# A change to a kernel

A Trainium2 kernel in raw Bass for eight cores. Each change is traced through the code before it is run; then its result is given, and at the end why.

## The inputs

From the reference program:

~~~python
kernel_name = 'mk_macaron_d1_jaxref_1024_57edb3'
def setup_inputs(seed: int = 0):
    np.random.seed(seed)
    _w = jnp.asarray
    def _L0_attn_setup():
        import jax, jax.numpy as jnp
        import numpy as np
        MAX_DIST = 8
        GUIDANCE_WEIGHT = 0.4
        EPS_MAG = 1e-06
        EPS_COS = 1e-08
        EPS_WSUM = 1e-08
        key = jax.random.key(seed)
        k1, k2 = jax.random.split(key)
        embeddings = jax.random.normal(k1, (4, 2048, 1024), dtype=jnp.float32)
        guidance_trajectories = jax.random.normal(k2, (512, 1024), dtype=jnp.float32)
        return {'embeddings': embeddings, 'guidance_trajectories': guidance_trajectories}
    _L0_attn_in = _L0_attn_setup()
    def _L0_ffn_setup():
        import jax, jax.numpy as jnp
        import numpy as np
        EPS = 1e-08
        def _ternary_linear(x, w):
            alpha = jnp.mean(jnp.abs(w))
            w_t = jnp.sign(w) * (jnp.abs(w) > 0.5 * alpha).astype(w.dtype)
            w_q = w + jax.lax.stop_gradient(w_t - w)
            d = x.shape[-1]
            rms = jnp.sqrt(jnp.sum(x * x, axis=-1, keepdims=True)) / jnp.sqrt(jnp.asarray(d, x.dtype))
            x_norm = x / (rms + EPS)
            return jnp.einsum('bsd,fd->bsf', x_norm, w_q)
        key = jax.random.key(seed)
        k1, k2, k3 = jax.random.split(key, 3)
        d_model, d_ff = (1024, 4096)
        B, S = (4, 4096)
        x = jax.random.normal(k1, (B, S, d_model), dtype=jnp.float32)
        w_up = jax.random.normal(k2, (d_ff, d_model), dtype=jnp.float32) * 0.02
        w_down = jax.random.normal(k3, (d_model, d_ff), dtype=jnp.float32) * 0.02
        return {'x': x, 'w_up': w_up, 'w_down': w_down}
    _L0_ffn_in = _L0_ffn_setup()
    _d = {
        "L0_attn_embeddings": _L0_attn_in["embeddings"],
        "L0_attn_guidance_trajectories": _L0_attn_in["guidance_trajectories"],
        "L0_ffn_w_up": _L0_ffn_in["w_up"],
        "L0_ffn_w_down": _L0_ffn_in["w_down"],
    }
    _x0 = _d["L0_attn_embeddings"]
    _d["L0_attn_embeddings"] = jax.random.normal(jax.random.fold_in(jax.random.key(seed), 1), (8, 4096, 1024), dtype=_x0.dtype)
    del _x0
    return _d
~~~

## The kernel

This version passes the check below. Parts that the changes do not touch are left out, as marked.

~~~python
import numpy as np
import concourse.bass as bass
import concourse.mybir as mybir
from concourse.bass_utils import run_bass_kernel_spmd
F32 = mybir.dt.float32
BF16 = mybir.dt.bfloat16
FP8 = mybir.dt.float8e4
AF = mybir.ActivationFunctionType
ALU = mybir.AluOpType
AX = mybir.AxisListType
S, D, G, F = 4096, 1024, 512, 4096
NCORE = 8
B = 256
DT, FT, GT = D // 128, F // 128, G // 128
NP = FT // 2
NQ = DT // 2
def wait(e, sem, value):
    if value > 0:
        e.wait_ge(sem, value)
def build(T=S):
    NB = T // B
    nc = bass.Bass("TRN2", target_bir_lowering=False)
    x_hbm = nc.dram_tensor("xT", [D, T], F32, kind="ExternalInput").ap()
    out_hbm = nc.dram_tensor("out", [D, T], F32, kind="ExternalOutput").ap()
    guid_hbm = nc.dram_tensor("guid", [G, D], F32, kind="ExternalInput").ap()
    guidT_hbm = nc.dram_tensor("guidT", [D, G], F32, kind="ExternalInput").ap()
    wup_hbm = nc.dram_tensor("wupP", [8 * 128, 4096], F32, kind="ExternalInput").ap()
    wdn_hbm = nc.dram_tensor("wdnP", [8 * 128, 4096], F32, kind="ExternalInput").ap()
    x_blk = x_hbm.rearrange("(t p) n -> p t n", p=128)
    out_blk = out_hbm.rearrange("(t p) n -> p t n", p=128)
    ARENA = 212544
    base, _ = nc.bump_sbuf(ARENA)
    off = [0]
    offs = {}
    def sb(name, cols, dtype, at=None):
        nbytes = cols * mybir.dt.size(dtype)
        if at is None:
            off[0] = (off[0] + 31) // 32 * 32
            at = off[0]
            off[0] += nbytes
        offs[name] = at
        return nc.alloc_sbuf_tensor_at(name, [128, cols], dtype, offset=base + at).ap()
    def tiles(ap, n):
        return ap.rearrange("p (t n) -> p t n", t=n)
    w8u = tiles(sb("w8u", DT * F, FP8), DT)
    w8d = tiles(sb("w8d", FT * D, FP8), DT)
    gsTf = sb("gsT", DT * G, F32)
    gsT = tiles(gsTf, DT)
    gd = tiles(sb("gd", GT * D, F32), GT)
    xn_h = sb("xn_h", DT * B, BF16)
    xn_l = sb("xn_l", DT * B, BF16)
    g_h = tiles(sb("g_h", FT * B, BF16), FT)
    g_l = tiles(sb("g_l", FT * B, BF16), FT)
    X = [sb(f"X{i}", DT * B, F32) for i in range(2)]
    cb = sb("cb", DT * B, F32)
    sq = sb("sq", DT * B, F32)
    dl = sb("dl", DT * B, F32)
    QTf = sb("QT", GT * B, F32, at=offs["dl"])
    QT = tiles(QTf, GT)
    YW = B + 8
    lnf = sb("ln", DT * YW, F32)
    ln = tiles(lnf, DT)
    P = [sb(f"P{i}", G, F32) for i in range(2)]
    gsq = sb("gsq", DT * G, F32, at=offs["gd"])
    tern = sb("tern", 4096, FP8, at=offs["P0"])
    junk = tiles(sb("junk", 8 * 512, BF16, at=offs["ln"]), 8)
    acc = sb("acc", 2 * B, F32)
    sA = sb("sA", B, F32)
    sB = sb("sB", B, F32)
    g32 = [sb(f"g32_{i}", 2 * B, F32) for i in range(2)]
    fA = sb("fA", B, F32)
    fB = sb("fB", B, F32)
    sS = sb("sS", B, F32)
    mg = sb("mg", B, F32)
    t2w = sb("t2w", YW, F32)
# ... lines 76 to 92 left out
    cols = {n: sb(n, 2, F32) for n in ("mgc", "t2c", "imc", "anc", "rc", "mx", "nb", "sm", "be")}
    assert off[0] <= ARENA, f"SBUF over budget: {off[0]}"
    UP_AT = [offs["g_h"], offs["g_l"], offs["gsT"], offs["gd"], offs["X0"], offs["sq"],
             offs["w8d"], offs["w8d"] + 16384]
    assert offs["X1"] == offs["X0"] + 8192 and offs["dl"] == offs["sq"] + 8192
    up = [sb(f"up{i}", 4096, F32, at=at) for i, at in enumerate(UP_AT)]
    dn = [sb(f"dn{i}", 4096, F32, at=UP_AT[2 + i]) for i in range(4)]
    SUMS = [4, 5, 0, 6, 1, 7, 2, 3]
    bank = [nc.alloc_psum_tensor(f"bank{i}", [128, 512], F32).ap() for i in range(8)]
    M, O, ST, SIM, IB = bank[0:2], bank[2:4], bank[4], bank[5:7], bank[7]
    NC = 135
    INF = [IB, SIM[0], SIM[1], IB]
    FIRST = 29
    def sem(name):
        return nc.alloc_semaphore(name)
    s_const, s_band = sem("constants_made"), sem("bands_masked")
    s_wu = [sem(f"wup_piece_{i}") for i in range(8)]
    s_wd = [sem(f"wdn_piece_{i}") for i in range(8)]
    s_wr = {i: sem(f"wdn_piece_again_{i}") for i in range(4, 8)}
    s_guid, s_guidT = sem("guid_loaded"), sem("guidT_loaded")
    s_cb, s_res = sem("x_loaded_for_norm"), [sem(f"x_loaded_residual_{i}") for i in range(2)]
    s_out = [sem(f"out_stored_{i}") for i in range(2)]
    s_ramp, s_abs, s_absd = sem("ramps_scaled"), sem("wup_abs_sums"), sem("wdn_abs_sums")
    s_absh = sem("wup_last_abs_sums")
    s_th, s_thp, s_tu, s_td = sem("threshold_steps"), sem("threshold_spread"), sem("wup_ternary"), sem("wdn_ternary")
    s_gsq, s_gt, s_gn, s_grt, s_gi, s_gs = (sem("guid_squares"), sem("guid_square_tree"), sem("guid_norms_pe"),
                                           sem("guid_norm_root"), sem("guid_inverse"), sem("guid_scaled"))
    s_mm1, s_mm2, s_ssq = sem("first_matmul_pair"), sem("second_matmul_pair"), sem("gelu_square_sums")
    s_gelu, s_gsqr, s_rt = sem("gelu_pair"), sem("gelu_squared_pair"), sem("gelu_rms_root")
    s_hi, s_lo, s_acc = sem("gelu_high_pair"), sem("gelu_low_pair"), sem("gelu_square_added")
    s_sc, s_evm, s_x = sem("out_scale_steps"), sem("out_scaled_pair"), sem("residual_added_pair")
    s_xn, s_xh, s_xl = sem("rows_normalised"), sem("rows_high"), sem("rows_low")
    s_t1, s_m1, s_c1, s_q1, s_u1, s_v1, s_r1, s_a1 = (
        sem("n1_row_tree"), sem("n1_mean_pe"), sem("n1_centred"), sem("n1_squared"), sem("n1_square_tree"),
        sem("n1_var_pe"), sem("n1_roots"), sem("n1_scale_steps"))
    s_t2, s_m2, s_c2, s_q2, s_u2, s_v2, s_r2, s_a2 = (
        sem("n2_row_tree"), sem("n2_mean_pe"), sem("n2_centred"), sem("n2_squared"), sem("n2_square_tree"),
        sem("n2_var_pe"), sem("n2_roots"), sem("n2_scale_steps"))
    s_ta, s_ma, s_ca, s_qa, s_ua, s_va, s_ra, s_aa = (
        sem("na_row_tree"), sem("na_mean_pe"), sem("na_centred"), sem("na_squared"), sem("na_square_tree"),
        sem("na_var_pe"), sem("na_root"), sem("na_scale"))
    s_ln, s_lnc, s_dl, s_dq, s_ud, s_mag = (sem("ln_rows"), sem("ln_carried"), sem("steps_taken"),
                                           sem("steps_squared"), sem("step_square_tree"), sem("magnitudes_pe"))
    s_mr, s_th2 = sem("magnitude_roots"), sem("magnitude_tanh")
    s_tk = sem("tanh_carried")
    s_al, s_cc, s_y, s_yc, s_u, s_iw = (sem("alpha_steps"), sem("column_steps"), sem("weighted_steps"),
                                        sem("weighted_carried"), sem("window_sums"), sem("weight_sums"))
    s_sim, s_mx, s_nb, s_exp, s_rs, s_be, s_bd = (sem("sims_tile"), sem("sims_max"), sem("sims_bias"), sem("exp_tile"),
                                                  sem("exp_inverse"), sem("beta"), sem("band_scaled"))
    s_qt, s_qe, s_qf, s_inf, s_ie, s_iv = (sem("q_tile"), sem("q_evacuated"), sem("q_carried"), sem("influence_pair"),
                                          sem("influence_steps"), sem("attention_added"))
    def f1(b):
        return 0 if b == 0 else 2 * b - 1
    def f2(b):
        return 2 * b + 2 if b < NB - 1 else 2 * NB - 1
    def pairs(x):
        return x.rearrange("p (t n) -> p t n", t=2)
    def wide(x, n):
        return x.unsqueeze(1).to_broadcast([128, n, B])
    def sync_prog(e):
        def rows(w, g):
            return w[g * 128:(g + 1) * 128, :]
# ... lines 155 to 168 left out
        e.wait_ge(s_td, 6)
        e.dma_start(out=tiles(X[0], DT), in_=x_blk[:, :, 0:B]).then_inc(s_res[0], 16)
        for g in (6, 7):
            e.wait_ge(s_td, 2 * (g - 2) + 2)
            e.dma_start(out=dn[g - 6], in_=rows(wdn_hbm, g)).then_inc(s_wr[g], 16)
        e.wait_ge(s_td, 14)
        e.dma_start(out=gsT, in_=guidT_hbm.rearrange("(t p) g -> p t g", p=128)).then_inc(s_guidT, 16)
        e.wait_ge(s_td, 16)
        e.wait_ge(s_gs, 1)
        e.dma_start(out=gd, in_=guid_hbm.rearrange("(t p) d -> p t d", p=128)).then_inc(s_guid, 16)
        for i in range(0, NB):
            if i + 1 < NB:
                b = i + 1
                if b >= 2:
                    e.wait_ge(s_out[b % 2], 16 * (b // 2))
                e.dma_start(out=tiles(X[b % 2], DT),
                            in_=x_blk[:, :, b * B:(b + 1) * B]).then_inc(s_res[b % 2], 16)
            if i + 2 < NB:
                b = i + 2
                e.wait_ge(s_xl, f1(b - 1) + 1)
                e.dma_start(out=tiles(cb, DT), in_=x_blk[:, :, b * B:(b + 1) * B]).then_inc(s_cb, 16)
            if i >= 0:
                e.wait_ge(s_x, 4 * f2(i) + 4)
                e.dma_start(out=out_blk[:, :, i * B:(i + 1) * B], in_=tiles(X[i % 2], DT)).then_inc(s_out[i % 2], 16)
        for k in range(2):
            e.wait_ge(s_out[k], 16 * ((NB + 1 - k) // 2))
    def gpsimd_prog(e):
        e.memset(ones, 1.0 / D).then_inc(s_const, 1)
        e.memset(eps5, 1e-5).then_inc(s_const, 1)
        e.memset(tiny, 1e-30).then_inc(s_const, 1)
        e.iota(bandC, pattern=[[-1, 128]], base=7, channel_multiplier=1,
               allow_small_or_imprecise_dtypes=True).then_inc(s_const, 1)
        e.iota(bandP, pattern=[[-1, 8]], base=-121, channel_multiplier=1,
               allow_small_or_imprecise_dtypes=True).then_inc(s_const, 1)
        e.iota(j8, pattern=[[0, 8]], base=-1, channel_multiplier=1,
               allow_small_or_imprecise_dtypes=True).then_inc(s_const, 1)
        e.iota(s8, pattern=[[1, 8]], base=-1, channel_multiplier=0,
               allow_small_or_imprecise_dtypes=True).then_inc(s_const, 1)
        e.wait_ge(s_ramp, 3)
        e.affine_select(out=bandC, in_=bandC, pattern=[[-1, 128]], compare_op=ALU.is_ge, fill=0.0,
# ... lines 209 to 224 left out
    def vector_prog(e):
# ... lines 226 to 247 left out
        def threshold(k, n):
            e.tensor_reduce(thr[:, 0:1], wsum[:, 64 * k:64 * k + 64], AX.X, ALU.add).then_inc(s_th, 1)
            e.wait_ge(s_thp, k + 1)
            e.tensor_scalar_mul(thr[:, 1:2], ST[:, 0:1], 0.5 * D / float(F * D)).then_inc(s_th, 1)
            e.wait_ge(s_th, n + 2)
            e.tensor_scalar_mul(thr[:, 2:3], thr[:, 1:2], -1.0).then_inc(s_th, 1)
            e.wait_ge(s_th, n + 3)
        def ternary(g, src, dst, done):
            if g:
                e.wait_ge(done, 2 * g)
            e.tensor_scalar(tern, src, thr[:, 2:3], None, ALU.is_lt, saturate=False).then_inc(done, 1)
            e.wait_ge(done, 2 * g + 1)
            n_t = dst.shape[1]
            e.scalar_tensor_tensor(dst, tiles(src, n_t), thr[:, 1:2], tiles(tern, n_t),
                                   ALU.is_gt, ALU.subtract, saturate=False).then_inc(done, 1)
        def ternary_up(g):
            ternary(g, up[g], w8u[:, :, g * 512:(g + 1) * 512], s_tu)
        def ternary_down(t):
            if t == 0:
                e.wait_ge(s_tu, 16)
            if t >= 4:
                e.wait_ge(s_wr[t], 16)
            ternary(t, dn[t if t < 4 else t % 2], w8d[:, t:t + 1, :], s_td)
        def abs_sum(g):
            n = 4 if g == 7 else 8
            e.wait_ge(s_wu[g], 16)
            e.tensor_reduce(wsum[:, 8 * g:8 * g + n], tiles(up[g][:, 0:512 * n], n), AX.X, ALU.add,
                            apply_absolute_value=True).then_inc(s_abs, 1)
        def tree(dst, src, done, n):
            e.tensor_add(dst[:, 0:4 * B], src[:, 0:4 * B], src[:, 4 * B:8 * B]).then_inc(done, 1)
            e.wait_ge(done, n + 1)
            e.tensor_add(dst[:, 0:2 * B], dst[:, 0:2 * B], dst[:, 2 * B:4 * B]).then_inc(done, 1)
            e.wait_ge(done, n + 2)
            e.tensor_add(dst[:, 0:B], dst[:, 0:B], dst[:, B:2 * B]).then_inc(done, 1)
        def scale_rows(c, scale, s_scale, v):
            e.wait_ge(s_scale, v)
            e.tensor_mul(tiles(c, DT), tiles(c, DT), wide(scale, DT)).then_inc(s_xn, 1)
        def split_rows(f, c):
            e.wait_ge(s_xn, f + 1)
            wait(e, s_mm1, 16 * f)
            e.tensor_copy(xn_h, c).then_inc(s_xh, 1)
            e.wait_ge(s_xh, f + 1)
            e.tensor_sub(xn_l, c, xn_h).then_inc(s_xl, 1)
        def rms_scale(a, b, s_root, s_a, n):
            e.wait_ge(s_root, n + 2)
            e.scalar_tensor_tensor(a, b, 1e-8, a, ALU.mult, ALU.add).then_inc(s_a, 1)
            e.wait_ge(s_a, n + 1)
            e.reciprocal(a, a).then_inc(s_a, 1)
        def ffn_pair(f, p):
            k = 16 * f + p
            g = g32[p % 2]
            e.wait_ge(s_gelu, k + 1)
            gh = g_h[:, 2 * p:2 * p + 2, :]
            gl = g_l[:, 2 * p:2 * p + 2, :]
            e.wait_ge(s_hi, k + 1)
            e.tensor_sub(gl, pairs(g), gh).then_inc(s_lo, 1)
            e.wait_ge(s_gsqr, k + 1)
            if p == 0:
                wait(e, s_ssq, f)
                e.tensor_copy(acc, g).then_inc(s_acc, 1)
            else:
                e.wait_ge(s_acc, k)
                e.tensor_add(acc, acc, g).then_inc(s_acc, 1)
        def ffn_scale(f):
            e.wait_ge(s_rt, f + 1)
            wait(e, s_x, 4 * f)
            e.tensor_scalar_add(sS, sS, 2e-8).then_inc(s_sc, 1)
            e.wait_ge(s_sc, 2 * f + 1)
            e.reciprocal(sS, sS).then_inc(s_sc, 1)
        def ffn_out(f, q, x, res):
            e.wait_ge(s_mm2, 4 * f + q + 1)
            if q == 0:
                e.wait_ge(s_sc, 2 * f + 2)
                if res is not None:
                    e.wait_ge(*res)
            o = O[q % 2]
            e.tensor_mul(pairs(o), pairs(o), wide(sS, 2)).then_inc(s_evm, 1)
            e.wait_ge(s_evm, 4 * f + q + 1)
            xs = x[:, 2 * q * B:(2 * q + 2) * B]
            e.tensor_add(xs, o, xs).then_inc(s_x, 1)
        def n1_mean(b):
            e.wait_ge(s_cb, 16 * (b + 1))
            if b >= 2:
                e.wait_ge(s_u, 8 * (b - 1))
            if b == 2:
                e.wait_ge(s_ie, FIRST)
            wait(e, s_v1, b)
            if b == 1:
                e.wait_ge(s_absd, 64)
            tree(lnf, cb, s_t1, 3 * b)
        def n1_centre(b):
            e.wait_ge(s_m1, b + 1)
            m = (SIM[0] if b >= 2 else ST)[:, 0:B]
            e.tensor_sub(tiles(cb, DT), tiles(cb, DT), wide(m, DT)).then_inc(s_c1, 1)
        def n1_var(b):
            e.wait_ge(s_q1, b + 1)
            tree(lnf, lnf, s_u1, 3 * b)
        def n1_scale(b):
            rms_scale(fA, fB, s_r1, s_a1, 2 * b)
            scale_rows(cb, fA, s_a1, 2 * b + 2)
        def n1_rows(b):
            split_rows(f1(b), cb)
        def n2_mean(b):
            e.wait_ge(s_iv, 4 * b + 4)
            tree(sq, X[b % 2], s_t2, 3 * b)
        def n2_centre(b):
            e.wait_ge(s_m2, b + 1)
            e.wait_ge(s_inf, 4 * b + 4)
            e.tensor_sub(tiles(dl, DT), tiles(X[b % 2], DT), wide(ST[:, 0:B], DT)).then_inc(s_c2, 1)
        def n2_var(b):
            e.wait_ge(s_q2, b + 1)
            tree(sq, sq, s_u2, 3 * b)
        def n2_rows(b):
            rms_scale(sA, sB, s_r2, s_a2, 2 * b)
            scale_rows(dl, sA, s_a2, 2 * b + 2)
            split_rows(f2(b), dl)
        def na_mean(b):
            e.wait_ge(s_x, 4 * f1(b) + 4)
            wait(e, s_v2, b)
            tree(sq, X[b % 2], s_ta, 3 * b)
        def na_centre(b):
            e.wait_ge(s_ma, b + 1)
            e.wait_ge(s_v1, min(b + 2, NB))
            e.tensor_sub(ln[:, :, 1:B + 1], tiles(X[b % 2], DT), wide(ST[:, 0:B], DT)).then_inc(s_ca, 1)
        def na_var(b):
            e.wait_ge(s_qa, b + 1)
            tree(sq, sq, s_ua, 3 * b)
        def na_scale(b):
            e.wait_ge(s_ra, b + 1)
            e.reciprocal(sB, sB).then_inc(s_aa, 1)
        def na_rows(b):
            e.wait_ge(s_aa, b + 1)
            e.tensor_mul(ln[:, :, 1:B + 1], ln[:, :, 1:B + 1], wide(sB, DT)).then_inc(s_ln, 1)
        def na_steps(b):
            e.wait_ge(s_ln, b + 1)
            before = lnc.unsqueeze(2) if b else ln[:, :, 1:2]
            e.tensor_copy(ln[:, :, 0:1], before).then_inc(s_lnc, 1)
            e.wait_ge(s_lnc, 2 * b + 1)
            e.tensor_copy(lnc.unsqueeze(2), ln[:, :, B:B + 1]).then_inc(s_lnc, 1)
            e.tensor_sub(tiles(dl, DT), ln[:, :, 1:B + 1], ln[:, :, 0:B]).then_inc(s_dl, 1)
        def na_mag(b):
            e.wait_ge(s_dq, b + 1)
            tree(sq, sq, s_ud, 3 * b)
        def at_alpha(b):
            e.wait_ge(s_mr, 2 * b + 1)
            e.reciprocal(al, mg).then_inc(s_al, 1)
            e.wait_ge(s_th2, 2 * b + 1)
            e.wait_ge(s_al, 3 * b + 1)
            e.tensor_mul(al, al, t2w[:, 7:B + 7]).then_inc(s_al, 1)
            e.wait_ge(s_al, 3 * b + 2)
            e.scalar_tensor_tensor(al, mg, 1e-6, al, ALU.is_gt, ALU.mult).then_inc(s_al, 1)
        def at_columns(b):
            c, n = cols, 6 * b
            e.wait_ge(s_mr, 2 * b + 2)
            e.reciprocal(c["imc"], c["mgc"]).then_inc(s_cc, 1)
            e.wait_ge(s_cc, n + 1)
            e.tensor_mul(c["anc"], c["mgc"], c["imc"]).then_inc(s_cc, 1)
            e.wait_ge(s_cc, n + 2)
            e.tensor_scalar(c["anc"], c["anc"], 1e-8, 0.5, ALU.max, ALU.mult).then_inc(s_cc, 1)
            e.wait_ge(s_cc, n + 3)
            e.reciprocal(c["anc"], c["anc"]).then_inc(s_cc, 1)
            e.wait_ge(s_cc, n + 4)
            e.tensor_mul(c["rc"], c["imc"], c["anc"]).then_inc(s_cc, 1)
            e.wait_ge(s_cc, n + 5)
            e.scalar_tensor_tensor(c["rc"], c["mgc"], 1e-6, c["rc"], ALU.is_gt, ALU.mult).then_inc(s_cc, 1)
        def at_max(b, k):
            t = 2 * b + k
            e.wait_ge(s_sim, t + 1)
            e.reduce_max(cols["mx"][:, k:k + 1], SIM[k], AX.X).then_inc(s_mx, 1)
            e.wait_ge(s_mx, t + 1)
            e.wait_ge(s_cc, 6 * b + 6)
            e.scalar_tensor_tensor(cols["nb"][:, k:k + 1], cols["rc"][:, k:k + 1], -1.0, cols["mx"][:, k:k + 1],
                                   ALU.mult, ALU.mult).then_inc(s_nb, 1)
        def at_beta(b, k):
            t = 2 * b + k
            sl = slice(k, k + 1)
            e.wait_ge(s_exp, t + 1)
            e.reciprocal(cols["sm"][:, sl], cols["sm"][:, sl]).then_inc(s_rs, 1)
            e.wait_ge(s_rs, t + 1)
            e.scalar_tensor_tensor(cols["be"][:, sl], cols["t2c"][:, sl], 0.4, cols["sm"][:, sl],
                                   ALU.mult, ALU.mult).then_inc(s_be, 1)
            e.wait_ge(s_be, t + 1)
            if t >= 2:
                e.wait_ge(s_qt, t - 1)
            e.tensor_scalar(bs[k], band0 if t == 0 else band, cols["be"][:, sl], None, ALU.mult).then_inc(s_bd, 1)
        def at_weighted(b):
            y = ln
            e.wait_ge(s_al, 3 * b + 3)
            e.tensor_mul(y[:, :, 7:B + 7], tiles(dl, DT), wide(al, DT)).then_inc(s_y, 1)
            if b:
                e.wait_ge(s_yc, 2 * b)
                e.tensor_copy(y[:, :, 0:7], tiles(yc, DT)).then_inc(s_yc, 1)
                e.wait_ge(s_tk, 2 * b)
                e.tensor_copy(t2w[:, 0:7], t2k).then_inc(s_tk, 1)
            else:
                e.memset(y[:, :, 0:7], 0.0).then_inc(s_yc, 1)
                e.memset(t2w[:, 0:7], 0.0).then_inc(s_tk, 1)
            e.wait_ge(s_y, b + 1)
            e.wait_ge(s_yc, 2 * b + 1)
            e.tensor_copy(tiles(yc, DT), y[:, :, B:B + 7]).then_inc(s_yc, 1)
        W = [0.1 + 0.9 * k / 7.0 for k in range(8)]
        def at_window(b, ks):
            y, u = ln, tiles(sq, DT)
            for k in ks:
                src = y[:, :, k:k + B]
                if k == 0:
                    e.wait_ge(s_yc, 2 * b + 2)
                    e.wait_ge(s_mag, b + 1)
                    e.tensor_scalar(u, src, 0.6 * W[0], None, ALU.mult).then_inc(s_u, 1)
                else:
                    e.wait_ge(s_u, 8 * b + k)
                    e.scalar_tensor_tensor(u, src, 0.6 * W[k], u, ALU.mult, ALU.add).then_inc(s_u, 1)
# ... lines 460 to 472 left out
        NW = 10
        def at_weights(b):
            n = b * NW + (29 if b else 0)
            e.wait_ge(s_th2, 2 * b + 1)
            e.wait_ge(s_tk, 2 * b + 1)
            e.tensor_copy(t2k, t2w[:, B:B + 7]).then_inc(s_tk, 1)
            for k in range(8):
                src = t2w[:, k:k + B]
                if k == 0:
                    e.wait_ge(s_yc, 2 * b + 2)
                    wait(e, s_iv, 4 * b)
                    e.tensor_scalar(iw, src, W[0], None, ALU.mult).then_inc(s_iw, 1)
                else:
                    e.wait_ge(s_iw, n)
                    e.scalar_tensor_tensor(iw, src, W[k], iw, ALU.mult, ALU.add).then_inc(s_iw, 1)
                n += 1
            if b == 0:
                e.wait_ge(s_iw, n)
                e.memset(iw[:, 0:8], 0.0).then_inc(s_iw, 1)
                n += 1
                for p in range(1, 8):
                    for j in range(1, p + 1):
                        c = 0.1 + 0.9 * (j - 1) / max(p - 1, 1)
                        e.wait_ge(s_iw, n)
                        e.scalar_tensor_tensor(iw[:, p:p + 1], t2w[:, 7 + j:8 + j], c, iw[:, p:p + 1],
                                               ALU.mult, ALU.add).then_inc(s_iw, 1)
                        n += 1
            e.wait_ge(s_iw, n)
            e.tensor_scalar_max(iw, iw, 1e-8).then_inc(s_iw, 1)
            e.wait_ge(s_iw, n + 1)
            e.reciprocal(iw, iw).then_inc(s_iw, 1)
        def iw_done(b):
            return (b + 1) * NW + 29
# ... lines 506 to 519 left out
        def at_out(b, q):
# ... lines 521 to 528 left out
            e.wait_ge(s_ie, n + 1)
            e.tensor_mul(tiles(sq[:, sl], 2), tiles(sq[:, sl], 2), wide(iw, 2)).then_inc(s_ie, 1)
            e.wait_ge(s_ie, n + 2)
            e.tensor_add(X[b % 2][:, sl], X[b % 2][:, sl], sq[:, sl]).then_inc(s_iv, 1)
        def guidance_norms():
            e.wait_ge(s_gsq, 1)
            e.tensor_add(gsq[:, 0:2048], gsq[:, 0:2048], gsq[:, 2048:4096]).then_inc(s_gt, 1)
            e.wait_ge(s_gt, 1)
            e.tensor_add(gsq[:, 0:1024], gsq[:, 0:1024], gsq[:, 1024:2048]).then_inc(s_gt, 1)
            e.wait_ge(s_gt, 2)
            e.tensor_add(gsq[:, 0:512], gsq[:, 0:512], gsq[:, 512:1024]).then_inc(s_gt, 1)
        def guidance_scale():
            e.wait_ge(s_grt, 1)
            e.tensor_scalar_max(gsq[:, 512:1024], gsq[:, 512:1024], 1e-8).then_inc(s_gi, 1)
            e.wait_ge(s_gi, 1)
            e.reciprocal(gsq[:, 512:1024], gsq[:, 512:1024]).then_inc(s_gi, 1)
            e.wait_ge(s_gi, 2)
            e.tensor_mul(gsT, gsT, gsq[:, 512:1024].unsqueeze(1).to_broadcast([128, DT, G])).then_inc(s_gs, 1)
# ... lines 547 to 557 left out
        e.wait_ge(s_absh, 4)
        threshold(0, 0)
        ternary_up(0)
        for g in range(1, 8):
            ternary_up(g)
            for p in (2 * g - 2, 2 * g - 1):
                if g == 1 and p == 0:
                    e.wait_ge(s_tu, 4)
                ffn_pair(0, p)
        ffn_pair(0, 14)
        ffn_pair(0, 15)
        e.wait_ge(s_absd, 64)
        threshold(1, 3)
        ternary_down(0)
        ternary_down(1)
        ternary_down(2)
        ffn_scale(0)
        ternary_down(3)
        ffn_out(0, 0, X[0], (s_res[0], 16))
        n1_mean(1)
        ternary_down(4)
        ternary_down(5)
        n1_centre(1)
        ffn_out(0, 1, X[0], None)
        ternary_down(6)
        ternary_down(7)
        n1_var(1)
        ffn_out(0, 2, X[0], None)
        n1_scale(1)
        ffn_out(0, 3, X[0], None)
        na_mean(0)
        n1_rows(1)
        guidance_norms()
        na_centre(0)
        na_var(0)
        guidance_scale()
        na_scale(0)
        na_rows(0)
        na_steps(0)
        na_mag(0)
        at_columns(0)
        at_alpha(0)
        at_weighted(0)
        at_max(0, 0)
        at_window(0, (0, 1, 2, 3))
        at_beta(0, 0)
        at_max(0, 1)
# ... lines 605 to 609 left out
        for i in range(NB):
            nx, n1 = i + 1 < NB, i + 2 < NB
            f = f1(i + 1)
            for p in range(NP):
                if nx:
                    ffn_pair(f, p)
                if i >= 0:
                    if p == 2:
                        q_carry(i)
                    if p in (5, 7, 9, 11):
                        at_out(i, (p - 5) // 2)
                    if p == 13:
                        n2_mean(i)
            b = i + 1
            if n1:
                n1_mean(i + 2)
            if i >= 0:
                n2_centre(i)
            if nx:
                ffn_scale(f)
            if i >= 0:
                n2_var(i)
            if nx:
                ffn_out(f, 0, X[b % 2], (s_res[b % 2], 16 * (b // 2 + 1)))
            if n1:
                n1_centre(i + 2)
            if i >= 0:
                n2_rows(i)
            if nx:
                ffn_out(f, 1, X[b % 2], None)
            if n1:
                n1_var(i + 2)
            if nx:
                ffn_out(f, 2, X[b % 2], None)
            if n1:
                n1_scale(i + 2)
            if nx:
                ffn_out(f, 3, X[b % 2], None)
            f = f2(i)
            for p in range(NP):
                if i >= 0:
                    ffn_pair(f, p)
                if nx:
                    if p == 0:
                        na_mean(i + 1)
                    if p == 4:
                        na_centre(i + 1)
                    if p == 7:
                        na_var(i + 1)
                    if p == 11:
                        na_scale(i + 1)
                    if p == 12:
                        na_rows(i + 1)
                    if p == 13:
                        na_steps(i + 1)
            if nx:
                na_mag(i + 1)
            if n1:
                n1_rows(i + 2)
            if i >= 0:
                ffn_scale(f)
                ffn_out(f, 0, X[i % 2], None)
            if nx:
                at_columns(i + 1)
                at_alpha(i + 1)
                at_weighted(i + 1)
                at_max(i + 1, 0)
                at_window(i + 1, (0, 1))
            if i >= 0:
                ffn_out(f, 1, X[i % 2], None)
            if nx:
                at_window(i + 1, (2, 3))
                at_beta(i + 1, 0)
                at_max(i + 1, 1)
                at_window(i + 1, (4, 5))
            if i >= 0:
                ffn_out(f, 2, X[i % 2], None)
            if nx:
                at_beta(i + 1, 1)
                at_window(i + 1, (6, 7))
                at_weights(i + 1)
            if i >= 0:
                ffn_out(f, 3, X[i % 2], None)
    def scalar_prog(e):
        def square(dst, src, done):
            e.activation(dst, src, AF.Square).then_inc(done, 1)
        def roots(psum, s_pe, v, a, b, done):
            e.wait_ge(s_pe, v)
            e.activation(a, psum, AF.Sqrt, bias=tiny).then_inc(done, 1)
            e.activation(b, psum, AF.Sqrt, bias=eps5).then_inc(done, 1)
        def n1_square(b):
            e.wait_ge(s_c1, b + 1)
            square(lnf[:, 0:DT * B], cb, s_q1)
        def n1_roots(b):
            if b:
                e.wait_ge(s_a1, 2 * b)
                e.wait_ge(s_xn, f1(b - 1) + 1)
            roots((SIM[1] if b >= 2 else ST)[:, 0:B], s_v1, b + 1, fA, fB, s_r1)
        def ffn_pair(f, p):
            k = 16 * f + p
            e.wait_ge(s_mm1, k + 1)
            wait(e, s_acc, k - 1)
            e.activation(g32[p % 2], M[p % 2], AF.Gelu).then_inc(s_gelu, 1)
            wait(e, s_mm2, 4 * f)
            if f == 0 and p == 0:
                e.wait_ge(s_tu, 2)
            e.activation(g_h[:, 2 * p:2 * p + 2, :], pairs(M[p % 2]), AF.Gelu).then_inc(s_hi, 1)
            e.wait_ge(s_gelu, k + 1)
            e.wait_ge(s_lo, k + 1)
            square(g32[p % 2], g32[p % 2], s_gsqr)
        def ffn_root(f):
            e.wait_ge(s_ssq, f + 1)
            wait(e, s_evm, 4 * f)
            e.activation(sS, IB[:, 0:B], AF.Sqrt, bias=tiny).then_inc(s_rt, 1)
        def abs_sum(n):
            g = SUMS[n]
            e.wait_ge(s_wd[g], 16)
            for h in range(8):
                if n:
                    e.wait_ge(s_absd, 8 * n + h - 7)
                e.activation(junk[:, h, :], dn[g % 4][:, 512 * h:512 * h + 512], AF.Abs,
                             accum_out=wsum[:, 64 + 8 * n + h:65 + 8 * n + h]).then_inc(s_absd, 1)
        e.wait_ge(s_const, 7)
        n1_square(0)
        n1_roots(0)
        e.wait_ge(s_wu[7], 16)
        e.wait_ge(s_v1, 1)
        for h in range(4, 8):
            e.activation(junk[:, h, :], up[7][:, 512 * h:512 * h + 512], AF.Abs,
                         accum_out=wsum[:, 56 + h:57 + h]).then_inc(s_absh, 1)
# ... lines 740 to 762 left out
        for i in range(-1, NB):
            nx, n1 = i + 1 < NB, i + 2 < NB
            f = f1(i + 1)
            if i >= 0:
                for p in range(NP):
                    if nx:
                        ffn_pair(f, p)
                    if p == 2:
# ... lines 771 to 773 left out
                        e.copy(tiles(QT[:, 3, :], 2), tiles(ST[:, 0:2 * NC], 2)[:, :, 0:128]).then_inc(s_qe, 2)
                if nx:
                    ffn_root(f)
                if i >= 0:
                    e.wait_ge(s_c2, i + 1)
                    square(sq, dl, s_q2)
                    if i >= 1:
                        e.wait_ge(s_xn, f2(i - 1) + 1)
                    e.wait_ge(s_ln, i + 1)
                    roots(ST[:, 0:B], s_v2, i + 1, sA, sB, s_r2)
                if n1:
                    n1_square(i + 2)
                    n1_roots(i + 2)
            f = f2(i)
            for p in range(NP):
                if i >= 0:
                    ffn_pair(f, p)
                if nx:
                    b = i + 1
                    if p == 6:
                        e.wait_ge(s_ca, b + 1)
                        e.activation(tiles(sq, DT), ln[:, :, 1:B + 1], AF.Square).then_inc(s_qa, 1)
                    if p == 10:
                        e.wait_ge(s_va, b + 1)
                        wait(e, s_a2, 2 * b)
                        e.activation(sB, ST[:, 0:B], AF.Sqrt, bias=eps5).then_inc(s_ra, 1)
            if nx:
                e.wait_ge(s_dl, i + 2)
                square(sq, dl, s_dq)
            if i >= 0:
                ffn_root(f)
            if nx:
                b = i + 1
                e.wait_ge(s_mag, b + 1)
                wait(e, s_al, 3 * b)
                e.activation(mg, ST[:, 0:B], AF.Sqrt, bias=tiny, scale=float(D)).then_inc(s_mr, 1)
                wait(e, s_nb, 2 * b)
                e.activation(cols["mgc"], ST[:, B:B + 2], AF.Sqrt, bias=tiny, scale=float(D)).then_inc(s_mr, 1)
                e.wait_ge(s_mr, 2 * b + 2)
                if b:
                    e.wait_ge(s_iw, iw_kept(b))
                e.activation(t2w[:, 7:B + 7], mg, AF.Tanh, scale=2.0).then_inc(s_th2, 1)
                wait(e, s_be, 2 * b)
                e.activation(cols["t2c"], cols["mgc"], AF.Tanh, scale=2.0).then_inc(s_th2, 1)
                for k in range(2):
                    t = 2 * b + k
                    e.wait_ge(s_nb, t + 1)
                    e.wait_ge(s_sim, t + 1)
                    wait(e, s_qt, t - 1)
                    e.activation(P[k], SIM[k], AF.Exp, scale=cols["rc"][:, k:k + 1], bias=cols["nb"][:, k:k + 1],
                                 accum_out=cols["sm"][:, k:k + 1]).then_inc(s_exp, 1)
    def iw_kept(b):
        return b * 10 + 29
    def tensor_prog(e):
        def spread(out, src, done):
            e.matmul(out, ones, src, start=True, stop=True).then_inc(done, 1)
        e.wait_ge(s_const, 1)
        def n1_mean(b):
            e.wait_ge(s_t1, 3 * b + 3)
            if b >= 2:
                e.wait_ge(s_ie, FIRST + 8 * (b - 2) + 3)
            else:
                wait(e, s_r1, 2 * b)
                if b:
                    e.wait_ge(s_th, 6)
            spread((SIM[0] if b >= 2 else ST)[:, 0:B], lnf[:, 0:B], s_m1)
        def n1_var(b):
            e.wait_ge(s_u1, 3 * b + 3)
            if b >= 2:
                e.wait_ge(s_ie, FIRST + 8 * (b - 2) + 5)
            spread((SIM[1] if b >= 2 else ST)[:, 0:B], lnf[:, 0:B], s_v1)
        def ffn_pair(f, p):
            k = 16 * f + p
            if p == 0:
                e.wait_ge(s_xl, f + 1)
            wait(e, s_hi, k - 1)
            for h in range(2):
                ft = 2 * p + h
                out = M[p % 2][:, h * B:(h + 1) * B]
                for t in range(DT):
                    w = w8u[:, t, ft * 128:(ft + 1) * 128]
                    e.matmul(out, w, xn_h[:, t * B:(t + 1) * B], start=(t == 0), stop=False)
                    inst = e.matmul(out, w, xn_l[:, t * B:(t + 1) * B], start=False, stop=(t == DT - 1))
            inst.then_inc(s_mm1, 1)
        def ffn_quarter(f, q, halves=(0, 1)):
            if halves[0] == 0:
                wait(e, s_x, 4 * f + q - 1)
            for h in halves:
                t = 2 * q + h
                if f == 0:
                    e.wait_ge(s_td, 2 * t + 2)
                out = O[q % 2][:, h * B:(h + 1) * B]
                for ft in range(FT):
                    if q == 0 and h == 0:
                        if ft == 0:
                            e.wait_ge(s_lo, 16 * f + 12)
                        elif ft >= 24 and ft % 2 == 0:
                            e.wait_ge(s_lo, 16 * f + ft // 2 + 1)
                    w = w8d[:, t, ft * 128:(ft + 1) * 128]
                    e.matmul(out, w, g_h[:, ft, :], start=(ft == 0), stop=False)
                    inst = e.matmul(out, w, g_l[:, ft, :], start=False, stop=(ft == FT - 1))
                if q == 0 and h == 0:
                    e.wait_ge(s_acc, 16 * f + 16)
                    if f:
                        e.wait_ge(s_rt, f)
                    if f % 2:
                        e.wait_ge(s_ie, FIRST + 8 * (f // 2) + 7)
                    e.matmul(IB[:, 0:B], ones, acc[:, 0:B], start=True, stop=False)
                    e.matmul(IB[:, 0:B], ones, acc[:, B:2 * B], start=False, stop=True).then_inc(s_ssq, 1)
            if halves[-1] == 1:
                inst.then_inc(s_mm2, 1)
        def sims(b, k):
            e.wait_ge(s_dl, b + 1)
            if b == 0:
                e.wait_ge(s_gs, 1)
            if b:
                e.wait_ge(s_ie, FIRST + 8 * (b - 1) + 5)
            if b + 1 < NB:
                if b >= 1:
                    e.wait_ge(s_c1, b + 2)
                    e.wait_ge(s_r1, 2 * b + 4)
            for t in range(DT):
                inst = e.matmul(SIM[k], dl[:, t * B + k * 128:t * B + k * 128 + 128], gsT[:, t, :],
                                start=(t == 0), stop=(t == DT - 1))
            inst.then_inc(s_sim, 1)
        def q_tile(b, k):
            e.wait_ge(s_bd, 2 * b + k + 1)
            e.wait_ge(s_exp, 2 * b + k + 1)
            if k == 0:
                e.wait_ge(s_mr, 2 * b + 2)
                wait(e, s_qf, 3 * b)
            for gt in range(GT):
                out = SIM[k][:, gt * NC:(gt + 1) * NC] if gt < 3 else ST[:, k * NC:(k + 1) * NC]
                inst = e.matmul(out, P[k][:, gt * 128:(gt + 1) * 128], bs[k][:, 0:NC], start=True, stop=True)
            inst.then_inc(s_qt, 1)
        def influence(b, q):
            if q == 0:
# ... lines 911 to 915 left out
            for h in range(2):
                t = 2 * q + h
                for gt in range(GT):
                    inst = e.matmul(INF[q][:, h * B:(h + 1) * B], gd[:, gt, t * 128:(t + 1) * 128], QT[:, gt, :],
                                    start=(gt == 0), stop=(gt == GT - 1))
            inst.then_inc(s_inf, 1)
        n1_mean(0)
        n1_var(0)
# ... lines 924 to 938 left out
        def guidance_norms():
            e.wait_ge(s_gt, 3)
            e.wait_ge(s_rt, 1)
            spread(IB, gsq[:, 0:512], s_gn)
        for i in range(-1, NB):
            nx, n1 = i + 1 < NB, i + 2 < NB
            f = f1(i + 1)
            if i >= 0:
                for p in range(NP):
                    if nx:
                        ffn_pair(f, p)
                    if i >= 0:
# ... lines 951 to 953 left out
                        if p in (4, 6, 8, 10):
                            influence(i, (p - 4) // 2)
                if nx:
                    ffn_quarter(f, 0, (0,))
                if i >= 0:
                    e.wait_ge(s_t2, 3 * i + 3)
                    e.wait_ge(s_qf, 3 * i + 3)
                    spread(ST[:, 0:B], sq[:, 0:B], s_m2)
                if nx:
                    ffn_quarter(f, 0, (1,))
                if n1:
                    n1_mean(i + 2)
                if nx:
                    ffn_quarter(f, 1, (0,))
                if i >= 0:
                    e.wait_ge(s_u2, 3 * i + 3)
                    e.wait_ge(s_c2, i + 1)
                    spread(ST[:, 0:B], sq[:, 0:B], s_v2)
                if nx:
                    ffn_quarter(f, 1, (1,))
                    ffn_quarter(f, 2)
                if n1:
                    n1_var(i + 2)
                if nx:
                    ffn_quarter(f, 3)
            f = f2(i)
            for p in range(NP):
                if i >= 0:
                    ffn_pair(f, p)
                if nx:
                    b = i + 1
                    if p == 3:
                        e.wait_ge(s_ta, 3 * b + 3)
                        wait(e, s_r2, 2 * b)
                        if b < 2:
                            e.wait_ge(s_r1, 2 * min(b + 2, NB))
# ... lines 990 to 996 left out
            if i >= 0:
                ffn_quarter(f, 0)
            if nx:
                b = i + 1
                e.wait_ge(s_ud, 3 * b + 3)
# ... lines 1002 to 1007 left out
            if i >= 0:
                ffn_quarter(f, 1)
            if nx:
                sims(i + 1, 1)
            if i >= 0:
# ... lines 1013 to 1021 left out
def kernel(L0_attn_embeddings, L0_attn_guidance_trajectories, L0_ffn_w_up,
# ... lines 1023 to 1032 left out
    in_maps = [{"xT": np.ascontiguousarray(x[b].T), **shared} for b in range(NCORE)]
    res = run_bass_kernel_spmd(nc, in_maps, core_ids=list(range(NCORE)))
    return np.stack([np.ascontiguousarray(res.results[b]["out"].T) for b in range(NCORE)], axis=0)
~~~

## The check

Each version is built for the chip and then run in the instruction-level simulator with its race detector on. The run must end, and the outputs must be finite and agree with the reference within bounds. A version can fail by a data race, a semaphore race, a deadlock, NaN or inf, wrong values, a read of memory that it has not written, or a refusal by the build. The simulator fills memory that was never written with NaN and refuses most reads of bytes that still belong to an earlier tile.

## Change 1, to the kernel above

~~~diff
--- before.py
+++ after.py
@@ -49,8 +49,10 @@
     gd = tiles(sb("gd", GT * D, F32), GT)
     xn_h = sb("xn_h", DT * B, BF16)
     xn_l = sb("xn_l", DT * B, BF16)
-    g_h = tiles(sb("g_h", FT * B, BF16), FT)
-    g_l = tiles(sb("g_l", FT * B, BF16), FT)
+    offs["g_h"] = (off[0] + 31) // 32 * 32
+    offs["g_l"] = offs["g_h"] + 2 * FT * B
+    g_hl = sb("g_hl", 2 * FT * B, BF16).rearrange("p (s t n) -> p s t n", s=2, t=FT)
+    g_h, g_l = g_hl[:, 0, :, :], g_hl[:, 1, :, :]
     X = [sb(f"X{i}", DT * B, F32) for i in range(2)]
     cb = sb("cb", DT * B, F32)
     sq = sb("sq", DT * B, F32)
@@ -117,10 +119,10 @@
     s_th, s_thp, s_tu, s_td = sem("threshold_steps"), sem("threshold_spread"), sem("wup_ternary"), sem("wdn_ternary")
     s_gsq, s_gt, s_gn, s_grt, s_gi, s_gs = (sem("guid_squares"), sem("guid_square_tree"), sem("guid_norms_pe"),
                                            sem("guid_norm_root"), sem("guid_inverse"), sem("guid_scaled"))
-    s_mm1, s_mm2, s_ssq = sem("first_matmul_pair"), sem("second_matmul_pair"), sem("gelu_square_sums")
+    s_mm1, s_mm2, s_ssq = sem("first_matmul_pair"), sem("second_matmul_tile"), sem("gelu_square_sums")
     s_gelu, s_gsqr, s_rt = sem("gelu_pair"), sem("gelu_squared_pair"), sem("gelu_rms_root")
     s_hi, s_lo, s_acc = sem("gelu_high_pair"), sem("gelu_low_pair"), sem("gelu_square_added")
-    s_sc, s_evm, s_x = sem("out_scale_steps"), sem("out_scaled_pair"), sem("residual_added_pair")
+    s_sc, s_evm, s_x = sem("out_scale_steps"), sem("out_scaled_tile"), sem("residual_parts_added")
     s_xn, s_xh, s_xl = sem("rows_normalised"), sem("rows_high"), sem("rows_low")
     s_t1, s_m1, s_c1, s_q1, s_u1, s_v1, s_r1, s_a1 = (
         sem("n1_row_tree"), sem("n1_mean_pe"), sem("n1_centred"), sem("n1_squared"), sem("n1_square_tree"),
@@ -188,7 +190,7 @@
                 e.wait_ge(s_xl, f1(b - 1) + 1)
                 e.dma_start(out=tiles(cb, DT), in_=x_blk[:, :, b * B:(b + 1) * B]).then_inc(s_cb, 16)
             if i >= 0:
-                e.wait_ge(s_x, 4 * f2(i) + 4)
+                e.wait_ge(s_x, 16 * f2(i) + 16)
                 e.dma_start(out=out_blk[:, :, i * B:(i + 1) * B], in_=tiles(X[i % 2], DT)).then_inc(s_out[i % 2], 16)
         for k in range(2):
             e.wait_ge(s_out[k], 16 * ((NB + 1 - k) // 2))
@@ -303,28 +305,31 @@
             e.tensor_sub(gl, pairs(g), gh).then_inc(s_lo, 1)
             e.wait_ge(s_gsqr, k + 1)
             if p == 0:
-                wait(e, s_ssq, f)
+                wait(e, s_x, 16 * f)
                 e.tensor_copy(acc, g).then_inc(s_acc, 1)
             else:
                 e.wait_ge(s_acc, k)
                 e.tensor_add(acc, acc, g).then_inc(s_acc, 1)
         def ffn_scale(f):
             e.wait_ge(s_rt, f + 1)
-            wait(e, s_x, 4 * f)
+            wait(e, s_x, 16 * f)
             e.tensor_scalar_add(sS, sS, 2e-8).then_inc(s_sc, 1)
             e.wait_ge(s_sc, 2 * f + 1)
             e.reciprocal(sS, sS).then_inc(s_sc, 1)
-        def ffn_out(f, q, x, res):
-            e.wait_ge(s_mm2, 4 * f + q + 1)
-            if q == 0:
+        def ffn_out(f, t, x, res):
+            n = 16 * f + 2 * t
+            e.wait_ge(s_mm2, 8 * f + t + 1)
+            wait(e, s_x, n)
+            if t == 0:
                 e.wait_ge(s_sc, 2 * f + 2)
                 if res is not None:
                     e.wait_ge(*res)
-            o = O[q % 2]
-            e.tensor_mul(pairs(o), pairs(o), wide(sS, 2)).then_inc(s_evm, 1)
-            e.wait_ge(s_evm, 4 * f + q + 1)
-            xs = x[:, 2 * q * B:(2 * q + 2) * B]
-            e.tensor_add(xs, o, xs).then_inc(s_x, 1)
+            e.tensor_mul(pairs(acc), pairs(O[t % 2]), wide(sS, 2)).then_inc(s_evm, 1)
+            xs = x[:, t * B:(t + 1) * B]
+            e.wait_ge(s_evm, 8 * f + t + 1)
+            e.tensor_add(xs, xs, acc[:, 0:B]).then_inc(s_x, 1)
+            e.wait_ge(s_x, n + 1)
+            e.tensor_add(xs, xs, acc[:, B:2 * B]).then_inc(s_x, 1)
         def n1_mean(b):
             e.wait_ge(s_cb, 16 * (b + 1))
             if b >= 2:
@@ -362,7 +367,7 @@
             scale_rows(dl, sA, s_a2, 2 * b + 2)
             split_rows(f2(b), dl)
         def na_mean(b):
-            e.wait_ge(s_x, 4 * f1(b) + 4)
+            e.wait_ge(s_x, 16 * f1(b) + 16)
             wait(e, s_v2, b)
             tree(sq, X[b % 2], s_ta, 3 * b)
         def na_centre(b):
@@ -572,19 +577,23 @@
         ternary_down(1)
         ternary_down(2)
         ffn_scale(0)
+        ffn_out(0, 0, X[0], (s_res[0], 16))
         ternary_down(3)
-        ffn_out(0, 0, X[0], (s_res[0], 16))
+        ffn_out(0, 1, X[0], None)
         n1_mean(1)
         ternary_down(4)
+        ffn_out(0, 2, X[0], None)
         ternary_down(5)
         n1_centre(1)
-        ffn_out(0, 1, X[0], None)
+        ffn_out(0, 3, X[0], None)
         ternary_down(6)
+        ffn_out(0, 4, X[0], None)
         ternary_down(7)
         n1_var(1)
-        ffn_out(0, 2, X[0], None)
+        ffn_out(0, 5, X[0], None)
         n1_scale(1)
-        ffn_out(0, 3, X[0], None)
+        ffn_out(0, 6, X[0], None)
+        ffn_out(0, 7, X[0], None)
         na_mean(0)
         n1_rows(1)
         guidance_norms()
@@ -627,24 +636,29 @@
                 n2_centre(i)
             if nx:
                 ffn_scale(f)
+                ffn_out(f, 0, X[b % 2], (s_res[b % 2], 16 * (b // 2 + 1)))
             if i >= 0:
                 n2_var(i)
             if nx:
-                ffn_out(f, 0, X[b % 2], (s_res[b % 2], 16 * (b // 2 + 1)))
+                ffn_out(f, 1, X[b % 2], None)
             if n1:
                 n1_centre(i + 2)
+            if nx:
+                ffn_out(f, 2, X[b % 2], None)
             if i >= 0:
                 n2_rows(i)
             if nx:
-                ffn_out(f, 1, X[b % 2], None)
+                ffn_out(f, 3, X[b % 2], None)
             if n1:
                 n1_var(i + 2)
             if nx:
-                ffn_out(f, 2, X[b % 2], None)
+                ffn_out(f, 4, X[b % 2], None)
+                ffn_out(f, 5, X[b % 2], None)
             if n1:
                 n1_scale(i + 2)
             if nx:
-                ffn_out(f, 3, X[b % 2], None)
+                ffn_out(f, 6, X[b % 2], None)
+                ffn_out(f, 7, X[b % 2], None)
             f = f2(i)
             for p in range(NP):
                 if i >= 0:
@@ -669,27 +683,37 @@
             if i >= 0:
                 ffn_scale(f)
                 ffn_out(f, 0, X[i % 2], None)
+                ffn_out(f, 1, X[i % 2], None)
             if nx:
                 at_columns(i + 1)
                 at_alpha(i + 1)
+            if i >= 0:
+                ffn_out(f, 2, X[i % 2], None)
+            if nx:
                 at_weighted(i + 1)
                 at_max(i + 1, 0)
                 at_window(i + 1, (0, 1))
             if i >= 0:
-                ffn_out(f, 1, X[i % 2], None)
+                ffn_out(f, 3, X[i % 2], None)
             if nx:
                 at_window(i + 1, (2, 3))
                 at_beta(i + 1, 0)
+            if i >= 0:
+                ffn_out(f, 4, X[i % 2], None)
+            if nx:
                 at_max(i + 1, 1)
                 at_window(i + 1, (4, 5))
             if i >= 0:
-                ffn_out(f, 2, X[i % 2], None)
+                ffn_out(f, 5, X[i % 2], None)
             if nx:
                 at_beta(i + 1, 1)
                 at_window(i + 1, (6, 7))
+            if i >= 0:
+                ffn_out(f, 6, X[i % 2], None)
+            if nx:
                 at_weights(i + 1)
             if i >= 0:
-                ffn_out(f, 3, X[i % 2], None)
+                ffn_out(f, 7, X[i % 2], None)
     def scalar_prog(e):
         def square(dst, src, done):
             e.activation(dst, src, AF.Square).then_inc(done, 1)
@@ -710,7 +734,7 @@
             e.wait_ge(s_mm1, k + 1)
             wait(e, s_acc, k - 1)
             e.activation(g32[p % 2], M[p % 2], AF.Gelu).then_inc(s_gelu, 1)
-            wait(e, s_mm2, 4 * f)
+            wait(e, s_mm2, 8 * f)
             if f == 0 and p == 0:
                 e.wait_ge(s_tu, 2)
             e.activation(g_h[:, 2 * p:2 * p + 2, :], pairs(M[p % 2]), AF.Gelu).then_inc(s_hi, 1)
@@ -719,7 +743,7 @@
             square(g32[p % 2], g32[p % 2], s_gsqr)
         def ffn_root(f):
             e.wait_ge(s_ssq, f + 1)
-            wait(e, s_evm, 4 * f)
+            wait(e, s_evm, 8 * f)
             e.activation(sS, IB[:, 0:B], AF.Sqrt, bias=tiny).then_inc(s_rt, 1)
         def abs_sum(n):
             g = SUMS[n]
@@ -856,13 +880,11 @@
                     inst = e.matmul(out, w, xn_l[:, t * B:(t + 1) * B], start=False, stop=(t == DT - 1))
             inst.then_inc(s_mm1, 1)
         def ffn_quarter(f, q, halves=(0, 1)):
-            if halves[0] == 0:
-                wait(e, s_x, 4 * f + q - 1)
             for h in halves:
                 t = 2 * q + h
+                wait(e, s_evm, 8 * f + t - 1)
                 if f == 0:
                     e.wait_ge(s_td, 2 * t + 2)
-                out = O[q % 2][:, h * B:(h + 1) * B]
                 for ft in range(FT):
                     if q == 0 and h == 0:
                         if ft == 0:
@@ -870,8 +892,8 @@
                         elif ft >= 24 and ft % 2 == 0:
                             e.wait_ge(s_lo, 16 * f + ft // 2 + 1)
                     w = w8d[:, t, ft * 128:(ft + 1) * 128]
-                    e.matmul(out, w, g_h[:, ft, :], start=(ft == 0), stop=False)
-                    inst = e.matmul(out, w, g_l[:, ft, :], start=False, stop=(ft == FT - 1))
+                    inst = e.matmul(pairs(O[t % 2]), w, g_hl[:, :, ft, :], start=(ft == 0), stop=(ft == FT - 1))
+                inst.then_inc(s_mm2, 1)
                 if q == 0 and h == 0:
                     e.wait_ge(s_acc, 16 * f + 16)
                     if f:
@@ -880,8 +902,6 @@
                         e.wait_ge(s_ie, FIRST + 8 * (f // 2) + 7)
                     e.matmul(IB[:, 0:B], ones, acc[:, 0:B], start=True, stop=False)
                     e.matmul(IB[:, 0:B], ones, acc[:, B:2 * B], start=False, stop=True).then_inc(s_ssq, 1)
-            if halves[-1] == 1:
-                inst.then_inc(s_mm2, 1)
         def sims(b, k):
             e.wait_ge(s_dl, b + 1)
             if b == 0:
~~~

### Trace

1. The diff, in order.
 - `g_h` and `g_l` become the two views of one tensor `g_hl`, and `offs["g_h"]` and `offs["g_l"]` are set by hand.
 - `s_mm2` and `s_evm` now count tiles (8 per f). `s_x` counts parts (16 per f).
 - sync's store wait becomes `16 * f2(i) + 16`.
 - Vector: the p == 0 copy into `acc` waits `s_x` instead of `s_ssq`. `ffn_out` works per tile through `acc`. `na_mean` and `ffn_scale` are recounted.
 - Vector schedule: eight `ffn_out` calls replace four in the prologue and in both loop halves.
 - Scalar: waits `8 * f` on `s_mm2` and `s_evm`.
 - Tensor: one 512-column matmul per ft into `O[t % 2]`, a wait on `s_evm`, and an increment per tile.

2. Layout. FT*B = 32*256 = 8192 bf16 values = 16384 bytes. `offs["g_l"] = offs["g_h"] + 2 * FT * B` is g_h + 16384, which is the start of slice s=1 of "p (s t n)". `sb` rounds `off[0]` by the same expression, so `g_hl` starts at `offs["g_h"]`. Later offsets are unchanged, since 32768 bytes replace 2*16384. `up[0]` and `up[1]` stay over the same bytes. The guards over them, `e.wait_ge(s_tu, 2)` on ACT and `e.wait_ge(s_tu, 4)` on DVE, remain.

3. Operands of the new matmul. `g_hl[:, :, ft, :]` is [128, 2, 256] with element steps 8192 and 1. Dim 0 is the partition. The output `pairs(O[t % 2])` is [128, 2, 256] over 512 fp32, exactly one 2 KiB bank, and the Trainium skill's TensorE page allows a moving operand of 128×512. The weight is still fp8 with bf16 moving, as before. The high half lands in columns 0-255 and the low half in 256-511. There is one start at ft=0 and one stop at ft=31, so a single group owns the bank and no second start clears it.

4. Are both halves written before PE reads them? Tile 0 waits `s_lo` 16f+12 at ft=0. That covers pairs 0-11, so ft 0-23. At ft=24 it waits 16f+13, and at ft=30 16f+16. DVE's `s_lo` follows its wait on `s_hi` k+1, so g_h is covered too. Later tiles come after these waits on the same queue. The strided read skips g_h tiles 24-31 while ACT still writes them. Would a coarse range check flag that? The passing prologue writes `w8u[:, :, g*512:...]` with the same kind of interleaved pattern while PE consumes other columns of w8u, so actual patterns appear to be compared. No real overlap exists.

5. Overwriting g for the next f. ACT's `wait(e, s_mm2, 8 * f)` demands all eight tiles of f-1. For f=1 that is 8, reached by tile 7's increment on its last matmul. DVE writes g_l only after `s_hi` of that pair, hence after the same wait. Closed.

6. O banks. Tile t waits `s_evm` 8f+t-1, and tile t-2 raises `s_evm` to 8f+(t-2)+1, the same number. For f=0, t=0 and 1 give -1 and 0, which are skipped. At t=2 the value is 1. For f=1, t=0 it is 7 (tile 6 of f=0), and t=1 gives 8 (tile 7). DVE's multiply is now the only reader of O. It completes with that increment, and the adds read `acc`, so `s_x` is not needed here. DVE reads one bank while PE writes the other.

7. `acc` reuse. PE reads acc for the square sums, then raises `s_ssq`. ACT waits `s_ssq` f+1 before `s_rt`, and DVE waits `s_rt` f+1 before `s_sc`. `ffn_out(f, 0)` waits `s_sc` 2f+2 before writing acc. Tile t waits `s_x` 16f+2t, so both adds of tile t-1 have read acc. For the next f, pair 0 waits `s_x` 16f, which is all sixteen adds of f-1. Was the dropped `s_ssq` wait needed? Those adds lie behind it already through `s_rt`.

8. Inside `ffn_out`. The multiply has one PSUM input and one SBUF input, with fp32 SBUF output. The first add waits `s_evm` 8f+t+1. The second waits `s_x` n+1, so the same-engine read of xs is guarded. At f=0, t=7: n=14, waits 8, then 15, final count 16. `na_mean(0)` waits 16*0+16 = 16. With NB=16 the last f is 31, ending at 512, and sync waits 16*31+16 = 512. The result x + O_hi*s + O_lo*s equals the old value up to rounding.

9. `sS`: ACT's overwrite waits `s_evm` 8f, all multiplies of f-1. It closes on the recount.

10. Prologue order. `ffn_out(0,0)` now precedes `ternary_down(3)`. X[0] loads after `s_td` 6, that is after pieces 0-2, and piece 3 is at `sq`/`dl`, so nothing is clobbered. Tile 2 needs `s_td` 6 and `s_evm` 1; tile 3 needs 8 and 2; tile 4 needs 10 and 3; tile 5 needs 12 and 4. `s_evm` 4 comes from `ffn_out(0,3)`, after `n1_centre(1)`, so PE must issue `n1_mean(1)` before tile 5. Likewise tile 7 needs `s_evm` 6, after DVE `n1_var(1)`. PE's prologue calls are in left-out lines. The printed loop has the order q0, mean, q1, q2, var, q3, which would satisfy both.

11. First loop half, f=1, i=0. PE: tile 0, m2, tile 1, n1_mean, tile 2, v2, tile 3, 4, 5, n1_var, 6, 7. DVE: centre (m2), out 0, n2_var, out 1, n1_centre, out 2, n2_rows, out 3, n1_var, out 4, 5, n1_scale, out 6, 7. Tile 2 needs out 0, which needs tile 0 and `s_rt`. v2 needs n2_var, placed after out 0. Tile 3 needs out 1, which needs tile 1. `n2_rows` needs v2, issued before tile 3. Tile 5 needs out 3. PE n1_var needs DVE n1_var, after out 3. Outs 4 and 5 need only tiles 4 and 5, issued earlier. No cycle.

12. Second half, f=2. PE: tiles 0, 1, then magnitudes and sims 0 (partly left out), tiles 2, 3, sims 1, then left-out lines. DVE: out 0, 1, columns, alpha, out 2, weighted, max 0, out 3, beta 0, out 4, max 1, out 5, beta 1, out 6, weights, out 7. Tiles 2 and 3 need outs 0 and 1, both ahead of the magnitude work. Out 4 needs tile 4, which needs out 2. Tiles 6 and 7 need outs 4 and 5, ahead of beta 1, so a `q_tile` on either side of quarter 3 does not close a cycle. At i=15 `nx` is false and only the eight outs remain.

13. Other uses of the renumbered semaphores could sit in left-out lines of `at_out`, `influence`, `scalar_prog` and `sync_prog`; the printed lines show none left stale. The riskiest new access is the multiply into `acc`, closed by `wait(e, s_x, n)` and the `s_sc` chain. No fault was found in the printed lines. The remaining doubt is the unseen PE prologue order. The forecast is that the version passes.

Verdict before the run: it passes the check (chance of passing: 87 in 100).

### Result

The version passed the check. It also gave the right result on a Trainium2 chip.

## Why change 1 passed

A near version read memory that it had not written, or went out of bounds:

~~~text
RuntimeError: Attempt to read data for sbuf tensor g_hl_51 (id: 14) accessed memory that's potentially conflicting with
  - g_h_49 (line 42, 
~~~

From that version to this one:

~~~diff
--- before.py
+++ after.py
@@ -50,8 +50,8 @@
     xn_h = sb("xn_h", DT * B, BF16)
     xn_l = sb("xn_l", DT * B, BF16)
-    g_h = tiles(sb("g_h", FT * B, BF16), FT)
-    g_l = tiles(sb("g_l", FT * B, BF16), FT)
-    assert offs["g_l"] == offs["g_h"] + 2 * FT * B
-    g_hl = sb("g_hl", 2 * FT * B, BF16, at=offs["g_h"]).rearrange("p (s t n) -> p s t n", s=2, t=FT)
+    offs["g_h"] = (off[0] + 31) // 32 * 32
+    offs["g_l"] = offs["g_h"] + 2 * FT * B
+    g_hl = sb("g_hl", 2 * FT * B, BF16).rearrange("p (s t n) -> p s t n", s=2, t=FT)
+    g_h, g_l = g_hl[:, 0, :, :], g_hl[:, 1, :, :]
     X = [sb(f"X{i}", DT * B, F32) for i in range(2)]
     cb = sb("cb", DT * B, F32)
~~~

The riskiest place is the merged operand `g_hl[:, :, ft, :]`, which reads the high and low halves in one matmul. ACT and DVE write those halves through `g_h` and `g_l`. The version holds because `g_h, g_l = g_hl[:, 0, :, :], g_hl[:, 1, :, :]` makes all three names views of one tensor.

The near version allocated `g_h` and `g_l` as their own tensors and laid `g_hl` over the same bytes with `at=offs["g_h"]`. Its run stopped on a read of `g_hl_51` as "potentially conflicting with" `g_h_49`. The bytes and their order were the same; only the tensor name through which they had been written differed. The deciding rule comes from the check's text and the message: most reads of bytes that still belong to another tensor are refused, and the matmul's read of `g_hl` was one of them.

The hand-set `offs["g_h"]` and `offs["g_l"]` keep `up[0]` and `up[1]` at their old addresses: 2*32*256 = 16384 bytes separate them.

The timing side rests on `wait(e, s_evm, 8 * f + t - 1)`, which guards the O bank, and on `wait(e, s_x, n)` together with the `s_sc` wait, which guard `acc`.

The trace in hindsight. The forecast was right. Steps 3, 6, 7 and 8 carry the verdict on the operand, the banks, `acc` and the counts. Recounted, tile 7 of f=0 has n=14 and ends `s_x` at 16, and f=31 ends it at 512.

Steps 1 and 2 established one tensor with two views but did not name ownership of bytes as the risk, which is what the near version failed on; step 13 ranked `acc` as riskiest instead. 

Step 4's "appear to be compared" was a guess. Steps 10 and 12 rested on left-out PE lines; the pass settles that their order does not deadlock at the size run, and that no count in the unseen lines broke the run.

To carry over. When a change reads two buffers through one combined operand, check that the writers' names are views of that same tensor, not separate tensors laid over its bytes; then recount every wait on semaphores whose unit changed.
